# A change to a kernel

A Trainium2 kernel in Tile. Each change is traced through the code before it is run; then its result is given, and at the end why.

## The inputs

From the reference program:

~~~python
kernel_name = 'mk_pixart_seq_d1_seqx_r2_67aa4b'
~~~

The reference program's inputs, by name, type and shape:

~~~text
x: float32 [16, 1024, 512]
ctx_1024: float32 [16, 64, 512]
cond_1024: float32 [16, 512]
L0_xcond_Wq: float32 [512, 512]
L0_xcond_bq: float32 [512]
L0_xcond_Wkv: float32 [512, 1024]
L0_xcond_bkv: float32 [1024]
L0_xcond_Wp: float32 [512, 512]
L0_xcond_bp: float32 [512]
L0_xcond_Wss_q: float32 [512, 1024]
L0_xcond_bss_q: float32 [1024]
L0_xcond_Wss_kv: float32 [512, 1024]
L0_xcond_bss_kv: float32 [1024]
~~~

## The kernel

This version passes the check below. Parts that the changes do not touch are left out, as marked.

~~~python
import math
from contextlib import ExitStack
import concourse.bass as bass
import concourse.tile as tile
from concourse import mybir
from concourse._compat import with_exitstack
from concourse.masks import make_identity
F32 = mybir.dt.float32
AF = mybir.ActivationFunctionType
ALU = mybir.AluOpType
AX = mybir.AxisListType
PSUM = bass.MemoryType.PSUM
P = 128
EPS = 1e-5
@with_exitstack
def cross_attention_block(
    ctx: ExitStack,
    tc: tile.TileContext,
    x: bass.AP,
    context: bass.AP,
    cond: bass.AP,
    w_q: bass.AP,
# ... lines 23 to 28 left out
    b_ss_q: bass.AP,
    w_ss_kv: bass.AP,
    b_ss_kv: bass.AP,
    out: bass.AP,
):
    nc = tc.nc
    B, LQ, H = x.shape
    LKV = context.shape[1]
    NH = 16
    DH = H // NH
    NC = H // P
    HPC = P // DH
    TB = 512
    NT = TB // P
    BPB = LQ // TB
    NB = B * BPB
    NJ = TB // 32
    HK = LKV // 2
    SCALE = 1.0 / math.sqrt(DH)
    assert H == 512 and 2 * LKV == P and BPB == 2 and NC == 4 and HPC == 4 and B == 16
    const = ctx.enter_context(tc.tile_pool(name="const", bufs=1))
    xpool = ctx.enter_context(tc.tile_pool(name="xpool", bufs=2))
    hpool = ctx.enter_context(tc.tile_pool(name="hpool", bufs=1))
    qpool = ctx.enter_context(tc.tile_pool(name="qpool", bufs=2))
    big = ctx.enter_context(tc.tile_pool(name="big", bufs=1))
    rpool = ctx.enter_context(tc.tile_pool(name="rpool", bufs=1))
    opool = ctx.enter_context(tc.tile_pool(name="opool", bufs=1))
    kvpool = ctx.enter_context(tc.tile_pool(name="kvpool", bufs=1))
    wpool = ctx.enter_context(tc.tile_pool(name="wpool", bufs=1))
    dram = ctx.enter_context(tc.tile_pool(name="dram", bufs=2, space=bass.MemoryType.DRAM))
    small = ctx.enter_context(tc.tile_pool(name="small", bufs=3))
    ps_s = ctx.enter_context(tc.tile_pool(name="ps_s", bufs=2, space=PSUM))
    ps_m = ctx.enter_context(tc.tile_pool(name="ps_m", bufs=1, space=PSUM))
# ... lines 62 to 64 left out
    def bank(name, k=None):
        if k is None:
            k = ring.pop(0)
            ring.append(k)
        return ps_m.tile([P, TB], F32, tag=f"mm{k}", name=name)
    early = opool.tile([P, NC, TB], F32, tag="ot", name="early").rearrange("p c n -> p (c n)")
    room = [0]
    def early_tile(p, n):
        room[0] += n
        return early[:p, room[0] - n : room[0]]
# ... lines 75 to 77 left out
    def rows_of(a, i):
        b, s = divmod(i, BPB)
        return a[b, s * TB : (s + 1) * TB, :].rearrange("(t p) h -> p t h", p=P)
    GROUPS = {"A": 0, "B": 1}
    PER = B // len(GROUPS)
    def load_x(i, ts=None):
        t = x_tiles[i] if ts and ts[0] else xpool.tile([P, NT, H], F32, tag="x", name=f"x_{i}")
        if i in GROUPS:
            b = GROUPS[i] * PER
            rows = context[b : b + PER].rearrange("b k h -> (b k) h")
            src = rows.rearrange("(t p) h -> p t h", p=P)
        else:
            src = rows_of(x, i)
        if ts is None:
            nc.sync.dma_start(t, src)
        else:
            for k in ts:
                nc.sync.dma_start(t[:, k, :], src[:, k, :])
        x_tiles[i] = t
    def load_residual(i):
        tag = "r" if i < NB - 1 else "x"
        r = xpool.tile([P, NT, H], F32, tag=tag, name=f"r_{i}")
        nc.sync.dma_start(r, rows_of(x, i))
        r_tiles[i] = r
    w_ss = {}
    SS_HOMES = {
        ("kv", 0): (big, "big0"),
        ("kv", 1): (big, "big1"),
        ("q", 0): (rpool, "spread"),
        ("q", 1): (qpool, "wq"),
    }
    def load_scale_shift(name, w, j, h):
        if h == 0:
            pool, tag = SS_HOMES[name, j]
            w_ss[name, j] = pool.tile([P, NC, H], F32, tag=tag, name=f"wss_{name}_{j}")
        at = h * H + j * (H // 2)
        nc.sync.dma_start(
            w_ss[name, j][:, :, h * (H // 2) : (h + 1) * (H // 2)],
            w[:, at : at + H // 2].rearrange("(c p) o -> p c o", p=P),
        )
    NBR = 6 * NC
    brow = early_tile(NBR, P)
    def load_biases():
        at = 0
        for src, n in ((b_ss_q, 2 * NC), (b_ss_kv, 2 * NC), (b_q, NC), (b_kv[0:H], NC)):
            nc.gpsimd.dma_start(brow[at : at + n, :], src.rearrange("(r f) -> r f", f=P))
            at += n
    w_k_sb = big.tile([P, NC, H], F32, tag="big3", name="w_k_sb")
    wv_sums = xpool.tile([P, 4, NC // 2, H // 2], F32, tag="r", name="wv_sums")
    w_v_sb = xpool.tile([P, NC, H], F32, tag="r", name="w_v_sb")
    def load_context_weights(j, m, k):
        t = (w_k_sb, w_v_sb)[j]
        half = H // 2
        at = j * H + m * half
        nc.sync.dma_start(
            t[:, 2 * k : 2 * k + 2, m * half : (m + 1) * half],
            w_kv[k * half : (k + 1) * half, at : at + half].rearrange("(c p) o -> p c o", p=P),
        )
    w_q_sb = const.tile([P, NC, H], F32, name="w_q_sb")
    def load_query_weights():
        nc.sync.dma_start(w_q_sb, w_q.rearrange("(c p) o -> p c o", p=P))
    b_v_sb = opool.tile([P, H], F32, tag="s1", name="b_v_sb")
    def load_value_bias():
        b = b_kv[H : 2 * H].rearrange("(o h) -> o h", o=1)
        nc.sync.dma_start(b_v_sb, b.to_broadcast([P, H]))
    b_p_sb = const.tile([P, H], F32, name="b_p_sb")
    w_p_sb = const.tile([P, NC, H], F32, name="w_p_sb")
    def load_projection_bias():
        nc.sync.dma_start(b_p_sb, b_p.rearrange("(o h) -> o h", o=1).to_broadcast([P, H]))
    def load_projection():
        nc.sync.dma_start(w_p_sb, w_p.rearrange("(c p) o -> p c o", p=P))
    ident = const.tile([P, P], F32, name="ident")
    make_identity(nc, ident)
    load_biases()
    eps_sb = const.tile([P, 1], F32, name="eps_sb")
    nc.vector.memset(eps_sb, EPS)
    ln_half = const.tile([P, 1], F32, name="ln_half")
    nc.vector.memset(ln_half, -math.log(2.0))
    BW = 32
    WARM = 36
    silu_t = early_tile(P, NC * BW).rearrange("p (c b) -> p c b", c=NC)
    nc.vector.memset(silu_t, 0.0)
    pc = bank("pc", 0)
    for c in range(NC):
        nc.tensor.transpose(
            pc[:, c * B : (c + 1) * B], c_sb[:, c * P : (c + 1) * P], ident[:B, :B]
        )
    pcv = pc[:, : NC * B].rearrange("p (c b) -> p c b", c=NC)
    den = early_tile(P, NC * B).rearrange("p (c b) -> p c b", c=NC)
    nc.scalar.activation(den, pcv, AF.Exp, scale=-1.0)
    nc.vector.tensor_scalar_add(den, den, 1.0)
    nc.vector.reciprocal(den, den)
    nc.vector.tensor_tensor(silu_t[:, :, :B], pcv, den, ALU.mult)
    bias_t = const.tile([P, NBR], F32, name="bias_t")
    bq_t = bias_t[:, 4 * NC : 5 * NC]
    bk_t = bias_t[:, 5 * NC : 6 * NC]
    def biases():
        pb = bank("pb", 1)
        nc.tensor.transpose(pb[:, :NBR], brow, ident[:NBR, :NBR])
        nc.vector.tensor_copy(bias_t, pb[:, :NBR])
        ones = bias_t[:, : 4 * NC].rearrange("p (n h c) -> p n h c", n=2, h=2)[:, :, 0, :]
        nc.vector.tensor_scalar_add(ones, ones, 1.0)
    ss, pss_tiles = {}, {}
    spares = {}
    def spare(name, half):
        if half == 0:
            spares[name] = ps_s.tile([P, 2, TB], F32, tag="s", name=name)
        return spares[name][:, half, :]
    def scale_shift_rows(name, h, e):
        if h == 0 and e == 0:
            pss_tiles[name] = [bank(f"ps{k}_kv", 2 + k) if name == "kv" else spare("ss_q", k) for k in range(2)]
        pss = pss_tiles[name][0]
        for c in range(NC):
            for p in (2 * e, 2 * e + 1):
                nc.tensor.matmul(
                    pss[32 * p : 32 * p + 32, h * P : (h + 1) * P],
                    lhsT=silu_t[:, c, :],
                    rhs=w_ss[name, h][:, c, p * P : (p + 1) * P],
                    start=(c == 0),
                    stop=(c == NC - 1),
                    skip_group_check=True,
                )
    ssr = {}
    def scale_shift_taken(name, h, n=1):
        ssr[name, h] = early_tile(P, n * P)
        nc.vector.tensor_copy(ssr[name, h], pss_tiles[name][0][:, h * P : (h + n) * P])
    def scale_shift(name, off, h, n=1):
        rows = ssr.pop((name, h))
        pst = pss_tiles[name][1]
        if h == 0:
            ss[name] = const.tile([P, 2 * NC, BW], F32, name=f"ss_{name}")
        for k in range(n):
            j = h + k
            nc.tensor.transpose(
                pst[:, j * P : (j + 1) * P], rows[:, k * P : (k + 1) * P], ident
            )
        for j in range(h, h + n):
            both_ = ss[name].rearrange("p (e j c) b -> p e j c b", e=2, j=2)[:, :, j]
            bias = bias_t[:, off : off + 2 * NC].rearrange("p (e j c) -> p e j c", e=2, j=2)
            nc.vector.tensor_tensor(
                both_,
                pst[:, j * P : (j + 1) * P].rearrange("p (e c b) -> p e c b", e=2, c=2),
                bias[:, :, j].unsqueeze(3).to_broadcast([P, 2, 2, BW]),
                ALU.add,
            )
    def row_stats(mv, r):
        bs = small.tile([P, 6], F32, tag="bs", name="bs")
        nc.vector.bn_stats(bs, r)
        nc.vector.bn_aggr(mv, bs)
    def rstd_of(mv, n, apart):
        rstd = small.tile([P, 2, n], F32, tag="rstdq", name="rstdq")
        work = small.tile([P, 4, n], F32, tag="workq", name="workq")
        half, w, ve, minus = (work[:, k, :] for k in range(4))
        mean, var = mv[:, :, 0], mv[:, :, 1]
        nc.scalar.activation(half, var, AF.Ln, bias=eps_sb)
        nc.scalar.activation(half, half, AF.Exp, scale=-0.5, bias=ln_half)
        if apart:
            nc.scalar.activation(w, half, AF.Square, scale=2.0)
            nc.scalar.activation(ve, var, AF.Identity, bias=eps_sb)
            nc.scalar.mul(minus, mean, -1.0)
            nc.gpsimd.tensor_tensor(w, ve, w, ALU.mult)
            nc.gpsimd.tensor_scalar(w, w, -1.0, 3.0, ALU.mult, ALU.add)
            nc.gpsimd.tensor_tensor(rstd[:, 0, :], w, half, ALU.mult)
            nc.gpsimd.tensor_tensor(rstd[:, 1, :], rstd[:, 0, :], minus, ALU.mult)
        else:
            tt = nc.vector.scalar_tensor_tensor
            tt(w, half, -4.0, half, ALU.mult, ALU.mult)
            tt(w, var, EPS, w, ALU.add, ALU.mult)
            tt(rstd[:, 0, :], w, 3.0, half, ALU.add, ALU.mult)
            tt(rstd[:, 1, :], rstd[:, 0, :], -1.0, mean, ALU.mult, ALU.mult)
        return rstd
    q_mv, q_rstd = {}, {}
    def q_stats(i, ts=range(NT)):
        if ts[0] == 0:
            q_mv[i] = small.tile([P, NT, 2], F32, tag="mvq", name=f"mvq_{i}")
        for t in ts:
            row_stats(q_mv[i][:, t, :], x_tiles[i][:, t, :])
    def q_scale(i, h=None):
        if h is None:
            q_rstd[i] = rstd_of(q_mv.pop(i), NT, True)
        else:
            q_rstd[i, h] = rstd_of(q_mv[i][:, 2 * h : 2 * h + 2], 2, False)
    def normalise(dst, src, rstd, j):
        nc.scalar.activation(
            dst, src, AF.Identity, bias=rstd[:, 1, j : j + 1], scale=rstd[:, 0, j : j + 1]
        )
    def hidden(i, ts):
        for t in ts:
            row = x_tiles[i][:, t, :]
            if i != "A":
                normalise(row, row, q_rstd[i], t)
                continue
            rstd, j = q_rstd[i, t // 2], t % 2
            if j == 0:
                nc.vector.tensor_scalar(
                    row, row, rstd[:, 0, j : j + 1], rstd[:, 1, j : j + 1], ALU.mult, ALU.add
                )
            else:
                normalise(row, row, rstd, j)
    def residual(i, ts=range(NT)):
        for t in ts:
            nc.gpsimd.tensor_add(r_tiles[i][:, t, :], r_tiles[i][:, t, :], b_p_sb)
    k_tiles, v_tiles = {}, {}
    xt_tiles, qt_tiles, ht_tiles = {}, {}, {}
    def turn(i, ts):
        if ts[0] == 0:
            ht_tiles[i] = hpool.tile([P, 4, NC, NT, 32], F32, tag="ht", name=f"ht_{i}")
        for t in ts:
            nc.vector.transpose(
                ht_tiles[i][:, :, :, t, :].rearrange("p k c b -> p c k b"),
                x_tiles[i][:, t, :].rearrange("p (c k b) -> p c k b", c=NC, k=4),
            )
        if ts[-1] == NT - 1:
            x_tiles.pop(i)
    def features_tile(i):
        if i in GROUPS:
            pool, tag = (big, "big0") if i == "A" else (qpool, "vb")
            t = pool.tile([P, NC, TB], F32, tag=tag, name=f"xk_{i}", bufs=1)
        else:
            t = qpool.tile([P, 4, NC, NT * 32], F32, tag="xt", name=f"xt_{i}")
        xt_tiles[i] = t
        return t
    def move(i, two=False, ks=range(4)):
        if ks[0] == 0:
            features_tile(i)
        ht, xt = ht_tiles[i], xt_tiles[i]
        if ks[-1] == 3:
            ht_tiles.pop(i)
        for k in ks:
            for g in range(4):
                (nc.gpsimd if two and g % 2 else nc.sync).dma_start(
                    xt[32 * k : 32 * k + 32, g],
                    ht[32 * g : 32 * g + 32, k].rearrange("p c t b -> p c (t b)"),
                )
    def turned_features(i, t):
        if t == 0:
            features_tile(i)
        if t < 2:
            spares[i, t] = ps_s.tile([P, 2, TB], F32, tag="s", name=f"pxk_{i}_{t}")
        turned[i, t] = spares[i, t % 2][:, t // 2, :]
        for c in range(NC):
            nc.tensor.transpose(
                turned[i, t][:, c * P : (c + 1) * P], x_tiles[i][:, t, c * P : (c + 1) * P], ident
            )
        if t == NT - 1:
            x_tiles.pop(i)
    turned = {}
    def modulated(i, k, n, eng):
        t = 2 * n if eng is nc.vector else 2 * n + 1
        for c in (2 * k, 2 * k + 1):
            for j in range(2):
                b = GROUPS[i] * PER + 2 * t + j
                at = c * P + j * LKV
                src = turned[i, t][:, at : at + LKV]
                dst = xt_tiles[i][:, c, t * P + j * LKV : t * P + (j + 1) * LKV]
                scale = ss["kv"][:, c, b : b + 1]
                shift = ss["kv"][:, NC + c, b : b + 1]
                if eng is nc.vector:
                    eng.tensor_scalar(dst, src, scale, shift, ALU.mult, ALU.add)
                else:
                    eng.activation(dst, src, AF.Identity, scale=scale, bias=shift)
    pxt = []
    def turned_products():
        features_tile(0)
        pxt.extend(spare(f"pxt_{c // 2}", c % 2) for c in range(NC))
        for t in range(NT):
            for c in range(NC):
                nc.tensor.transpose(
                    pxt[c][:, t * P : (t + 1) * P], x_tiles[0][:, t, c * P : (c + 1) * P], ident
                )
        x_tiles.pop(0)
    def turned_scaled(c):
        nc.scalar.activation(
            xt_tiles[0][:, :, c].rearrange("p g (t b) -> p t g b", t=NT),
            pxt[c].rearrange("p (t g b) -> p t g b", t=NT, g=4),
            AF.Identity,
            scale=ss["q"][:, c, 0:1],
            bias=ss["q"][:, NC + c, 0:1],
        )
    def scale_features(i, cs=range(NC)):
        xt, b = xt_tiles[i], i // BPB
        for c in cs:
            nc.scalar.activation(
                xt[:, :, c, :],
                xt[:, :, c, :],
                AF.Identity,
                scale=ss["q"][:, c, b : b + 1],
                bias=ss["q"][:, NC + c, b : b + 1],
            )
    HO, HT, HC = H // 2, TB // 2, NC // 2
    wsums, xsums = {}, {}
    def column_half(w, m, k):
        return w[:, k * HC : (k + 1) * HC, m * HO : (m + 1) * HO]
    def column_sums(name, w, tile_, steps=range(4), eng=nc.gpsimd):
        t = wsums[name] = tile_
        for k in steps:
            a, b, op = (
                (column_half(w, 1, 0), column_half(w, 1, 1), ALU.add),
                (t[:, 0], column_half(w, 0, 0), ALU.subtract),
                (column_half(w, 0, 0), column_half(w, 1, 0), ALU.subtract),
                (column_half(w, 0, 1), t[:, 1], ALU.subtract),
            )[k]
            eng.tensor_tensor(t[:, k], a, b, op)
    def feature_half(i, k, n):
        if i in GROUPS:
            return xt_tiles[i][:, k * HC : (k + 1) * HC, n * HT : (n + 1) * HT]
        return xt_tiles[i][:, 2 * n : 2 * n + 2, k * HC : (k + 1) * HC, :]
    def feature_sums(i, eng=nc.gpsimd, steps=range(4)):
        if i in GROUPS:
            if i not in xsums:
                pool, tag = (big, "big1") if i == "A" else (opool, "ot")
                xsums[i] = pool.tile([P, 4, HC, HT], F32, tag=tag, name=f"xk_sums_{i}")
        else:
            if "q" not in xsums:
                xsums["q"] = qpool.tile([P, 4, 2, HC, P], F32, tag="wq", name="xt_sums")
            xsums[i] = xsums["q"]
        t = xsums[i]
        b12 = feature_half(i, 0, 1)
        for k in steps:
            dst, a, b = (
                (t[:, 0], feature_half(i, 1, 1), b12),
                (b12, b12, feature_half(i, 0, 0)),
                (t[:, 1], feature_half(i, 1, 1), b12),
                (t[:, 2], feature_half(i, 1, 0), t[:, 1]),
            )[k]
            eng.tensor_tensor(dst, a, b, ALU.subtract)
    CONTEXT_BANKS = {
        ("A", "k"): (0, 1),
# ... lines 406 to 410 left out
    def operands(i, name, n):
        w, ws, t = {"q": w_q_sb, "k": w_k_sb, "v": w_v_sb}[name], wsums.get(name), xsums.get(i)
        return {
            1: lambda: (column_half(w, 0, 0), feature_half(i, 0, 0)),
            2: lambda: (column_half(w, 0, 1), feature_half(i, 1, 0)),
            3: lambda: (ws[:, 3], feature_half(i, 1, 1)),
            4: lambda: (column_half(w, 1, 1), t[:, 2]),
            5: lambda: (ws[:, 0], feature_half(i, 0, 1)),
            6: lambda: (ws[:, 1], t[:, 1]),
            7: lambda: (ws[:, 2], t[:, 0]),
        }[n]()
    def seven(i, name, n, banks):
# ... lines 423 to 425 left out
        if new:
            qa[name, k] = bank(f"p{name}_{i}_{n}", banks[k])
        acc_ = qa[name, k]
        for m in range(2):
# ... lines 430 to 446 left out
    def seed(i, name, banks):
        qa[name, 1] = bank(f"p{name}_{i}_2", banks[1])
        nc.scalar.copy(qa[name, 1], qa[name, 0])
    OUTS = {1: (0, 0, 0), 2: (1, 0, 0), 6: (0, 1, 0), 7: (1, 1, 1), 3: (0, 0, 1)}
    ADDS = {2: (1, 0, 0), 5: (0, 1, 1), 4: (1, 1, 0)}
    def query_product(i, n):
        seven(i, "q", n, (0, 1))
    def query_seed(i):
        seed(i, "q", (0, 1))
    def places(dst, name, h, k, o):
        pq = qa[name, k][:, o % 2 * HT : (o % 2 + 1) * HT]
        dst = dst[:, o, :].rearrange("p (t g b) -> p g t b", t=NT, g=4)
        return (
            pq.rearrange("p (g t b) -> p g t b", g=2, t=NT),
            dst[:, 2 * h : 2 * h + 2],
        )
    def query_out(i, n):
        k, m, h = OUTS[n]
        if n == 2:
            qt_tiles[i] = qpool.tile([P, NC, TB], F32, tag="qt", name=f"qt_{i}", bufs=1)
        for o in (2 * m, 2 * m + 1):
            src, dst = places(qt_tiles[i], "q", h, k, o)
            nc.scalar.activation(dst, src, AF.Identity, bias=bq_t[:, o : o + 1])
    def query_added(i, n):
        k, m, h = ADDS[n]
        for o in (2, 3):
            src, dst = places(qt_tiles[i], "q", h, k, o)
            nc.vector.tensor_tensor(dst, src, dst, ALU.add)
    K_all = {g: kvpool.tile([P, NC, TB], F32, tag=f"K{g}", name=f"K_{g}") for g in GROUPS}
    V_all = {g: kvpool.tile([P, PER, 2, P], F32, tag=f"V{g}", name=f"V_{g}") for g in GROUPS}
# ... lines 477 to 480 left out
    def key_out(i, n):
        k, m, h = OUTS[n]
        for o in (2 * m, 2 * m + 1):
            src = qa["k", k][:, o % 2 * HT : (o % 2 + 1) * HT]
            dst = K_all[i][:, o, h * HT : (h + 1) * HT]
            nc.scalar.activation(dst, src, AF.Identity, bias=bk_t[:, o : o + 1])
    def key_added(i, n):
        k, m, h = ADDS[n]
        src = qa["k", k].rearrange("p (o n) -> p o n", o=2)
        dst = K_all[i][:, 2 * m : 2 * m + 2, h * HT : (h + 1) * HT]
        nc.vector.tensor_tensor(dst, src, dst, ALU.add)
    stages = {}
    def value_places(i, m, h, k):
        if i not in stages:
            stages[i] = wpool.tile([P, NT, H], F32, tag="WT", name=f"stage_{i}")
        dst = stages[i][:, 2 * h : 2 * h + 2, m * HO : (m + 1) * HO]
        return qa["v", k].rearrange("p (t f) -> p t f", t=2), dst
    def value_out(i, n):
        k, m, h = OUTS[n]
        src, dst = value_places(i, m, h, k)
        b = b_v_sb[:, m * HO : (m + 1) * HO]
        nc.vector.tensor_tensor(dst, src, b.unsqueeze(1).to_broadcast([P, 2, HO]), ALU.add)
    def value_added(i, n):
        k, m, h = ADDS[n]
        src, dst = value_places(i, m, h, k)
        nc.vector.tensor_tensor(dst, src, dst, ALU.add)
    def value_move(i, cs):
        alone = PER - 1 if i == "B" else None
        for c in cs:
            m = c // 2
            cols = slice(c * P, (c + 1) * P)
            for j in range(2):
                ts = list(range(NT))
                if alone is not None and alone % 2 == j:
                    ts.remove(alone // 2)
                nc.sync.dma_start(
                    V_all[i][64 * m : 64 * m + 64, 2 * ts[0] + j : 2 * ts[-1] + j + 1 : 2, c % 2, :],
                    stages[i][j * LKV : (j + 1) * LKV, ts[0] : ts[-1] + 1, cols],
                )
            for z in range(2 if alone is not None else 0):
                at = alone % 2 * LKV + z * HK
                nc.sync.dma_start(
                    V_all[i][32 * c : 32 * c + 32, alone, z, :],
                    stages[i][at : at + HK, alone // 2, cols],
                )
    def context_product(i, name, n):
        seven(i, name, n, CONTEXT_BANKS[i, name])
    def context_out(i, name, n):
        if i != "A" and n == 1:
            seed(i, name, CONTEXT_BANKS[i, name])
        elif n in OUTS and (i, n) != ("A", 2):
            (key_out if name == "k" else value_out)(i, n)
        else:
            (key_added if name == "k" else value_added)(i, n)
    def paired(i):
        return i < NB - 2
    s_tiles, m_tiles = {}, {}
    s_banks = {}
    def score_products(i, z):
        kt, qt = k_tiles[i // BPB], qt_tiles[i]
        pss = [ps_s.tile([P, 2, TB], F32, tag="s", name=f"ps_{i}_{z}_{e}") for e in range(2)]
# ... lines 542 to 551 left out
        if z == 0:
            m_tiles[i] = small.tile([P, 2, HPC, NJ], F32, tag="m2", name=f"m2_{i}")
        if i < NB - 1:
            pool, tag = big, f"big{i % 2 * 2 if z == 0 else 1}"
        else:
            pool, tag = ((hpool, "ht"), (qpool, "xt"))[z]
        s_tiles[i, z] = pool.tile([P, HPC, TB], F32, tag=tag, name=f"s_{i}_{z}")
        s_banks[i, z] = pss
    def maximum(i, z, e):
        nc.vector.tensor_reduce(
            m_tiles[i][:, z, 2 * e : 2 * e + 2, :],
            s_banks[i, z][e].rearrange("p r (j a) -> p r j a", a=32),
            AX.X,
            ALU.max,
            apply_transpose=True,
        )
    def copied(i, z, e):
        nc.scalar.copy(s_tiles[i, z][:, 2 * e : 2 * e + 2, :], s_banks[i, z][e])
    def scores(i, z, crossed=False):
        score_products(i, z)
        maximum(i, z, 0)
        copied(i, z, 1 if crossed else 0)
        maximum(i, z, 1)
        copied(i, z, 0 if crossed else 1)
    def both(dst, src, op):
        nc.vector.tensor_reduce(dst, src.rearrange("p z r j -> p (r j) z"), AX.X, op)
    def spread(i, src, name, other=False):
        if other:
            t = qpool.tile([P, 4, NC, NT * 32], F32, tag="xt", name=name)
            t = t.rearrange("p g c n -> p (g c n)")
        else:
            t = rpool.tile([P, HPC * TB], F32, tag="spread", name=name)
        nc.vector.transpose(t, src.unsqueeze(2).to_broadcast([P, HPC * NJ, 32]))
        return t.rearrange("p (r q) -> p r q", r=HPC)
    mb_tiles = {}
    def maxima(i):
        m = small.tile([P, HPC * NJ], F32, tag="m", name=f"m_{i}")
        both(m, m_tiles.pop(i), ALU.max)
        mb_tiles[i] = spread(i, m, f"mb_{i}", other=i == NB - 1)
    def subtract(i, eng=nc.gpsimd, zs=(0, 1)):
        for z in zs:
            eng.tensor_tensor(s_tiles[i, z], s_tiles[i, z], mb_tiles[i], ALU.subtract)
    l_tiles = {}
    raw_tiles = {}
    def weights(i, z):
        s = p = s_tiles[i, z]
        if z == 1 and paired(i):
            raw_tiles[i] = s
            p = s_tiles[i, z] = big.tile([P, HPC, TB], F32, tag="big3", name=f"p_{i}")
        nc.scalar.activation(p, s, AF.Exp, scale=SCALE)
    def swapped(i):
        for g in range(2):
            at = 64 * g
            nc.sync.dma_start(s_tiles[i, 1][at : at + 32], s_tiles[i, 0][at + 32 : at + 64])
    def again(i, g):
        at = 64 * g
        nc.scalar.activation(
            s_tiles[i, 0][at + 32 : at + 64], raw_tiles[i][at : at + 32], AF.Exp, scale=SCALE
        )
        if g == 1:
            raw_tiles.pop(i)
    def sums(i, z):
        if z == 0:
            l_tiles[i] = small.tile([P, 2, HPC, NJ], F32, tag="l2", name=f"l2_{i}", bufs=1)
        nc.vector.tensor_reduce(
            l_tiles[i][:, z],
            s_tiles[i, z].rearrange("p r (j a) -> p r j a", a=32),
            AX.X,
            ALU.add,
            apply_transpose=True,
        )
    vb_tiles = {}
    def inverse(i):
        v = small.tile([P, HPC * NJ], F32, tag="v", name=f"v_{i}")
        both(v, l_tiles.pop(i), ALU.add)
        nc.vector.reciprocal(v, v)
        vb_tiles[i] = spread(i, v, f"vb_{i}", other=i == NB - 1)
    def divide(i, eng=nc.gpsimd):
        vb = vb_tiles.pop(i)
        for z in range(2):
            eng.tensor_tensor(s_tiles[i, z], s_tiles[i, z], vb, ALU.mult)
    sum_tiles, lt_tiles, vt_rows = {}, {}, {}
    def total(i):
        if 0 < i < NB - 2:
            t = qpool.tile([P, HPC, TB], F32, tag="vb", name=f"sum_{i}", bufs=1)
        else:
            pool, tag = (xpool, "x") if i else (big, "big2")
            t = pool.tile([P, HPC, TB], F32, tag=tag, name=f"sum_{i}")
        nc.gpsimd.tensor_tensor(t, s_tiles[i, 0], s_tiles[i, 1], ALU.add)
        sum_tiles[i] = t
    def row_total(i):
        lt_tiles[i] = small.tile([P, HPC, NJ], F32, tag="lt", name=f"lt_{i}")
        nc.vector.tensor_reduce(
            lt_tiles[i],
            sum_tiles.pop(i).rearrange("p r (j a) -> p r j a", a=32),
            AX.X,
            ALU.add,
            apply_transpose=True,
        )
    def halves_total(i):
        lt_tiles[i] = small.tile([P, HPC, NJ], F32, tag="lt", name=f"lt_{i}")
        both(lt_tiles[i].rearrange("p r j -> p (r j)"), l_tiles.pop(i), ALU.add)
    def inverse_rows(i):
        lt = lt_tiles.pop(i)
        nc.vector.reciprocal(lt, lt)
        v = small.tile([P, NC, NJ], F32, tag="vr", name=f"vr_{i}")
        d = dram.tile([NC, 32, HPC, NJ], F32, tag="lt", name=f"ltd_{i}")
        nc.sync.dma_start(d.rearrange("c a r j -> (c a) r j"), lt)
        for r in range(HPC):
            nc.sync.dma_start(v[32 * r : 32 * r + 32], d[:, :, r, :].rearrange("c a j -> a c j"))
        vt_rows[i] = v
    def spread_rows(i):
        v = vt_rows.pop(i).rearrange("p c j -> p (c j)")
        t = qpool.tile([P, NC, TB], F32, tag="vb", name=f"vb_{i}", bufs=1)
        nc.vector.transpose(
            t.rearrange("p c q -> p (c q)"), v.unsqueeze(2).to_broadcast([P, NC * NJ, 32])
        )
        vb_tiles[i] = t
    def divided(i):
        vb = vb_tiles.pop(i)
        pool, tag = (big, "big2") if i == NB - 2 else (opool, "ot")
        ot = pool.tile([P, NC, TB], F32, tag=tag, name=f"ot_{i}")
        ot_tiles[i] = ot
        po = po_tiles.pop(i)
        for e in range(len(po)):
            if len(po) == NC:
                nc.vector.tensor_tensor(ot[:, e, :], po[e], vb[:, e, :], ALU.mult)
            else:
                cs = slice(2 * e, 2 * e + 2)
                nc.vector.tensor_tensor(ot[:, cs, :], po[e], vb[:, cs, :], ALU.mult)
    po_tiles, ot_tiles = {}, {}
    def mix(i, apart=True, ks=(None,) * NC):
        vt = v_tiles[i // BPB]
        if apart:
            pairs = [ps_s.tile([P, 2, TB], F32, tag="s", name=f"po_{i}_{e}") for e in range(2)]
            po = [pairs[c // 2][:, c % 2, :] for c in range(NC)]
            po_tiles[i] = pairs
        else:
            po = [bank(f"po_{i}_{c}", ks[c]) for c in range(NC)]
            po_tiles[i] = po
        for z in range(2):
            p = s_tiles.pop((i, z))
            if paired(i):
                for r in range(HPC):
                    for g in range(2):
# ... lines 697 to 703 left out
                        )
                continue
            for r in range(HPC):
                for c in range(NC):
# ... lines 708 to 715 left out
    def mixed(i, es=(0, 1)):
        if es[0] == 0:
            if i == NB - 2:
                ot = hpool.tile([P, 4, NC, NT, 32], F32, tag="ht", name=f"ot_{i}")
                ot_tiles[i] = ot.rearrange("p k c t b -> p k (c t b)")
            else:
                ot_tiles[i] = opool.tile([P, NC, TB], F32, tag="ot", name=f"ot_{i}")
        n = NC // len(po_tiles[i])
        for e in es:
            for c in range(2 * e, 2 * e + 2, n):
                dst = ot_tiles[i][:, c : c + n, :] if n > 1 else ot_tiles[i][:, c, :]
                nc.scalar.copy(dst, po_tiles[i][c // n])
    pp_tiles = {}
    def project(i, t, later=False):
        pp = bank(f"pp_{i}_{t}")
        for c in range(NC):
            nc.tensor.matmul(
# ... lines 733 to 741 left out
    def projected(i, t):
        r = r_tiles[i]
        nc.vector.tensor_add(r[:, t, :], pp_tiles.pop((i, t)), r[:, t, :])
        nc.sync.dma_start(rows_of(out, i)[:, t, :], r[:, t, :])
        if t == NT - 1:
            r_tiles.pop(i)
    wt = {}
    def half_weights(k, o):
        return w_p_sb[:, k * HC : (k + 1) * HC, o * HO : (o + 1) * HO]
    def weight_sums():
        tt = nc.gpsimd.tensor_tensor
        WT = wt[0] = wpool.tile([P, 4, HC, HO], F32, tag="WT", name="WT")
        tt(WT[:, 0], half_weights(0, 1), half_weights(1, 1), ALU.add)
        tt(WT[:, 1], WT[:, 0], half_weights(0, 0), ALU.subtract)
        tt(WT[:, 2], half_weights(0, 0), half_weights(0, 1), ALU.subtract)
        tt(WT[:, 3], half_weights(1, 0), WT[:, 1], ALU.subtract)
    b_first, b_second = b_p_sb[:, :HO], b_p_sb[:, HO:]
    b_diff = const.tile([P, HO], F32, name="b_diff")
    acc = {}
    def acc_bank(i, n):
        if n == 2 and i >= NB - 2:
            return 1 if i == NB - 2 else 3
        return (2 if n in (1, 6, 5, 3) else 3) - (2 if i == NB - 1 else 0)
    def biased(i, k):
        b = b_first if k == 2 else b_diff
        k = acc_bank(i, 1 if k == 2 else 7)
        acc[k] = bank(f"pp_{i}_{k}", k)
        b = b.unsqueeze(1).to_broadcast([P, 2, HO])
        nc.scalar.copy(acc[k].rearrange("p (t h) -> p t h", t=2), b)
    s1_tiles, s2_tiles = {}, {}
    def half_rows(i, m, k):
        return ot_tiles[i][:, k * HC : (k + 1) * HC, m * HT : (m + 1) * HT]
    def row_sums(i, n):
        tt = nc.gpsimd.tensor_tensor
        if n == 0:
            s1_tiles[i] = opool.tile([P, HC, HT], F32, tag="s1", name=f"s1_{i}")
            tt(s1_tiles[i], half_rows(i, 1, 0), half_rows(i, 0, 0), ALU.subtract)
            tt(half_rows(i, 1, 0), half_rows(i, 1, 1), half_rows(i, 1, 0), ALU.subtract)
        else:
            s2_tiles[i] = opool.tile([P, HC, HT], F32, tag="s2", name=f"s2_{i}")
            tt(s2_tiles[i], half_rows(i, 1, 1), s1_tiles[i], ALU.subtract)
            tt(half_rows(i, 0, 1), half_rows(i, 0, 1), s2_tiles[i], ALU.subtract)
    def product(i, n):
# ... lines 785 to 795 left out
        if n == 2:
            acc[k] = bank(f"pp_{i}_{n}", k)
        for t in range(2):
            for c in range(HC):
# ... lines 800 to 807 left out
    def added(i, n):
        m, o = {1: (0, 0), 2: (0, 0), 6: (0, 1), 7: (1, 1), 5: (1, 1), 4: (0, 1), 3: (1, 0)}[n]
        r = r_tiles[i][:, 2 * m : 2 * m + 2, o * HO : (o + 1) * HO]
        k = acc_bank(i, n)
        a = acc[k].rearrange("p (t h) -> p t h", t=2)
        if i == NB - 1:
            for ts in ((0,), (1,)) if n == 3 else ((0, 1),):
                ts = slice(ts[0], ts[-1] + 1)
                nc.vector.tensor_add(r[:, ts, :], a[:, ts, :], r[:, ts, :])
                if n in (2, 3, 4, 5):
                    dst = rows_of(out, i)[:, 2 * m : 2 * m + 2, o * HO : (o + 1) * HO]
                    nc.sync.dma_start(dst[:, ts, :], r[:, ts, :])
            return
        nc.vector.tensor_add(r, a, r)
        if n in (3, 4):
            nc.sync.dma_start(
                rows_of(out, i)[:, 2 * m : 2 * m + 2, :], r_tiles[i][:, 2 * m : 2 * m + 2, :]
            )
    w_k_sums = big.tile([P, 4, HC, HO], F32, tag="big2", name="w_k_sums")
    warm = bank("warm", 1)
    for _ in range(WARM):
        nc.tensor.transpose(warm[:, :P], ident, ident)
    load_x("A", (0,))
    load_x("A", (1,))
    load_scale_shift("kv", w_ss_kv, 0, 0)
    load_scale_shift("kv", w_ss_kv, 0, 1)
    load_context_weights(0, 0, 0)
    load_x("A", (2,))
    load_x("A", (3,))
    load_scale_shift("kv", w_ss_kv, 1, 0)
    load_scale_shift("kv", w_ss_kv, 1, 1)
    q_stats("A", (0,))
    q_stats("A", (1,))
    q_stats("A", (2,))
    q_stats("A", (3,))
    biases()
    scale_shift_rows("kv", 0, 0)
    scale_shift_rows("kv", 0, 1)
    q_scale("A", 0)
    q_scale("A", 1)
    hidden("A", (3,))
    hidden("A", (0,))
    hidden("A", (1,))
    turned_features("A", 0)
    load_context_weights(0, 1, 0)
    load_context_weights(0, 1, 1)
    turned_features("A", 1)
    load_context_weights(0, 0, 1)
    scale_shift_taken("kv", 0)
    hidden("A", (2,))
    turned_features("A", 2)
    turned_features("A", 3)
    column_sums("k", w_k_sb, w_k_sums, (0,))
    load_context_weights(1, 0, 0)
    load_context_weights(1, 0, 1)
    scale_shift("kv", 2 * NC, 0)
    load_x(0)
    scale_shift_rows("kv", 1, 0)
    scale_shift_rows("kv", 1, 1)
    column_sums("k", w_k_sb, w_k_sums, (2,))
    modulated("A", 0, 0, nc.scalar)
    modulated("A", 0, 0, nc.vector)
    scale_shift_taken("kv", 1)
    scale_shift("kv", 2 * NC, 1)
    modulated("A", 1, 1, nc.scalar)
    modulated("A", 1, 0, nc.vector)
    context_product("A", "k", 1)
    load_scale_shift("q", w_ss_q, 0, 0)
    load_scale_shift("q", w_ss_q, 0, 1)
    context_product("A", "v", 1)
    column_sums("k", w_k_sb, w_k_sums, (1,))
    modulated("A", 1, 0, nc.scalar)
    context_product("A", "k", 2)
    modulated("A", 0, 1, nc.vector)
    modulated("A", 1, 1, nc.vector)
    modulated("A", 0, 1, nc.scalar)
    context_out("A", "k", 1)
    feature_sums("A", nc.vector, (0,))
    context_product("A", "v", 2)
    feature_sums("A", nc.vector, (1,))
    context_out("A", "k", 2)
    q_stats(0, (0,))
    load_scale_shift("q", w_ss_q, 1, 0)
    load_scale_shift("q", w_ss_q, 1, 1)
    feature_sums("A", nc.vector, (2,))
    load_context_weights(1, 1, 0)
    load_context_weights(1, 1, 1)
    load_value_bias()
    q_stats(0, (1,))
    context_product("A", "k", 7)
    context_out("A", "k", 7)
    load_x("B")
    q_stats(0, (2,))
    q_stats(0, (3,))
    context_product("A", "k", 6)
    q_scale(0)
    scale_shift_rows("q", 0, 0)
    scale_shift_rows("q", 0, 1)
    column_sums("v", w_v_sb, wv_sums, (0,))
    column_sums("v", w_v_sb, wv_sums, (1,))
    hidden(0, (2,))
    hidden(0, (0,))
    scale_shift_rows("q", 1, 0)
    scale_shift_rows("q", 1, 1)
    feature_sums("A", nc.vector, (3,))
    scale_shift_taken("q", 0, 2)
    w_q_sums = qpool.tile([P, 4, HC, HO], F32, tag="wq", name="w_q_sums")
    context_product("A", "k", 4)
    load_query_weights()
    scale_shift("q", 0, 0, 2)
    hidden(0, (3,))
    hidden(0, (1,))
    load_x(1)
    turned_products()
    context_out("A", "v", 1)
    context_out("A", "k", 6)
    context_out("A", "v", 2)
    context_product("A", "k", 5)
    q_stats("B", (0,))
    q_stats("B", (1,))
    turned_scaled(1)
    column_sums("v", w_v_sb, wv_sums, (2,))
    turned_scaled(2)
    turned_scaled(3)
    column_sums("v", w_v_sb, wv_sums, (3,))
    q_stats("B", (2,))
    context_product("A", "v", 6)
    column_sums("k", w_k_sb, w_k_sums, (3,))
    q_stats("B", (3,))
    turned_scaled(0)
    context_product("A", "v", 7)
    context_out("A", "k", 4)
    feature_sums(0, nc.gpsimd, (0,))
    context_out("A", "k", 5)
    context_product("A", "k", 3)
    q_scale("B")
    hidden("B", (0,))
    context_out("A", "v", 7)
    hidden("B", (1,))
    feature_sums(0, nc.gpsimd, (1,))
    context_out("A", "v", 6)
    hidden("B", (3,))
    turned_features("B", 0)
    modulated("B", 0, 0, nc.vector)
    q_stats(1, (0,))
    column_sums("q", w_q_sb, w_q_sums, (2,))
    turned_features("B", 1)
    context_out("A", "k", 3)
    column_sums("q", w_q_sb, w_q_sums, (0,))
    q_stats(1, (1,))
    hidden("B", (2,))
    context_product("A", "v", 5)
    q_stats(1, (2,))
    feature_sums(0, nc.gpsimd, (2,))
    turned_features("B", 2)
    q_stats(1, (3,))
    modulated("B", 0, 0, nc.scalar)
    context_out("A", "v", 5)
    modulated("B", 1, 0, nc.scalar)
    load_projection()
    query_product(0, 1)
    load_projection_bias()
    turned_features("B", 3)
    q_scale(1)
    query_seed(0)
    hidden(1, (0,))
    hidden(1, (1,))
    hidden(1, (2,))
    hidden(1, (3,))
    modulated("B", 1, 1, nc.vector)
    context_product("A", "v", 4)
    column_sums("q", w_q_sb, w_q_sums, (1,))
    context_product("A", "v", 3)
    modulated("B", 0, 1, nc.scalar)
    modulated("B", 0, 1, nc.vector)
    turn(1, (0,))
    turn(1, (1,))
    turn(1, (2,))
    column_sums("q", w_q_sb, w_q_sums, (3,))
    feature_sums(0, nc.gpsimd, (3,))
    query_product(0, 2)
    turn(1, (3,))
    query_out(0, 2)
    context_out("A", "v", 3)
    load_x(2)
    q_stats(2, (0,))
    q_stats(2, (1,))
    move(1, two=True, ks=(0,))
    q_stats(2, (2,))
    modulated("B", 1, 1, nc.scalar)
    move(1, two=True, ks=(1,))
    move(1, two=True, ks=(2,))
    feature_sums("B", nc.gpsimd, (0,))
    query_product(0, 6)
    context_product("B", "k", 1)
    move(1, two=True, ks=(3,))
    query_out(0, 6)
    q_stats(2, (3,))
    q_scale(2)
    query_product(0, 7)
    query_out(0, 7)
    context_out("A", "v", 4)
    context_out("B", "k", 1)
    query_product(0, 5)
    load_x(3)
# ... lines 1013 to 1015 left out
    hidden(2, (1,))
    scale_features(1, (3,))
    query_added(0, 5)
    query_product(0, 3)
    hidden(2, (3,))
    modulated("B", 1, 0, nc.vector)
    turn(2, (0,))
    query_added(0, 4)
    feature_sums("B", nc.gpsimd, (1,))
    query_out(0, 3)
    scale_features(1, (2,))
    feature_sums("B", nc.gpsimd, (2,))
    context_product("B", "k", 6)
    scale_features(1, (0,))
    load_x(4)
    turn(2, (1,))
    turn(2, (2,))
    turn(2, (3,))
    scale_features(1, (1,))
    move(2, ks=(0,))
    move(2, ks=(1,))
# ... lines 1037 to 1044 left out
    q_stats(3, (2,))
    context_out("B", "k", 6)
    query_product(1, 1)
    feature_sums(1, nc.gpsimd, (0,))
    feature_sums(1, nc.gpsimd, (1,))
    feature_sums("B", nc.gpsimd, (3,))
    context_product("B", "k", 2)
    query_seed(1)
    feature_sums(1, nc.gpsimd, (2,))
    context_out("B", "k", 2)
    q_stats(3, (3,))
    q_scale(3)
    score_products(0, 1)
    move(2, ks=(3,))
    query_product(1, 2)
    context_product("B", "k", 7)
    hidden(3, (1,))
    query_product(1, 6)
    context_product("B", "k", 5)
    maximum(0, 1, 0)
    feature_sums(1, nc.gpsimd, (3,))
    maximum(0, 1, 1)
    maxima(0)
# ... lines 1068 to 1082 left out
    turn(3, (1,))
    context_out("B", "k", 7)
    subtract(0, zs=(1,))
    query_out(1, 7)
    value_move("A", (0,))
    query_product(1, 5)
    query_added(1, 5)
    context_product("B", "k", 4)
    context_out("B", "k", 5)
    scale_features(2, (0,))
    scale_features(2, (1,))
    turn(3, (2,))
    weights(0, 0)
    query_product(1, 3)
    context_product("B", "k", 3)
    query_product(1, 4)
    load_x(5)
# ... lines 1100 to 1102 left out
    q_stats(4, (2,))
    context_out("B", "k", 3)
    context_out("B", "k", 4)
    query_added(1, 4)
    move(3, ks=(1,))
    query_out(1, 3)
    scale_features(2, (3,))
    move(3, ks=(2,))
    q_stats(4, (3,))
    context_product("B", "v", 1)
    total(0)
    scale_features(2, (2,))
    score_products(1, 0)
    context_out("B", "v", 1)
    feature_sums(2, nc.gpsimd, (0,))
    query_product(2, 1)
    row_total(0)
    context_product("B", "v", 2)
    swapped(0)
    q_scale(4)
    feature_sums(2, nc.gpsimd, (1,))
    feature_sums(2, nc.gpsimd, (2,))
    maximum(1, 0, 0)
    hidden(4, (0,))
    hidden(4, (1,))
    context_product("B", "v", 6)
    context_out("B", "v", 2)
    maximum(1, 0, 1)
    context_out("B", "v", 6)
    query_seed(2)
    copied(1, 0, 0)
    copied(1, 0, 1)
    move(3, ks=(3,))
    context_product("B", "v", 7)
    context_out("B", "v", 7)
    feature_sums(2, nc.gpsimd, (3,))
    again(0, 0)
    score_products(1, 1)
    scale_features(3, (3,))
    inverse_rows(0)
    context_product("B", "v", 5)
    scale_features(3, (1,))
    maximum(1, 1, 0)
    nc.gpsimd.tensor_tensor(b_diff, b_second, b_first, ALU.subtract)
    maximum(1, 1, 1)
    maxima(1)
    context_product("B", "v", 4)
    context_out("B", "v", 5)
    query_product(2, 6)
    context_out("B", "v", 4)
    load_residual(0)
    value_move("B", (3,))
# ... lines 1155 to 1163 left out
    copied(1, 1, 0)
    context_product("B", "v", 3)
    spread_rows(0)
    context_out("B", "v", 3)
    query_out(2, 2)
    query_out(2, 6)
# ... lines 1170 to 1177 left out
    weights(1, 1)
    scale_features(3, (0,))
    divided(0)
    biased(0, 2)
# ... lines 1182 to 1198 left out
    move(4, ks=(0,))
    scale_features(3, (2,))
    swapped(1)
    move(4, ks=(1,))
# ... lines 1203 to 1210 left out
    weight_sums()
    feature_sums(3, nc.gpsimd, (0,))
    q_stats(5, (3,))
    copied(2, 0, 0)
    score_products(2, 1)
    row_total(1)
    query_seed(3)
    q_scale(5)
    biased(0, 3)
    query_product(3, 2)
# ... lines 1221 to 1224 left out
    query_out(3, 2)
    feature_sums(3, nc.gpsimd, (1,))
    move(4, ks=(3,))
    added(0, 6)
# ... lines 1229 to 1233 left out
    again(1, 1)
    feature_sums(3, nc.gpsimd, (2,))
    inverse_rows(1)
    added(0, 5)
# ... lines 1238 to 1241 left out
    copied(2, 1, 0)
    feature_sums(3, nc.gpsimd, (3,))
    copied(2, 1, 1)
    hidden(5, (1,))
# ... lines 1246 to 1251 left out
    hidden(5, (3,))
    scale_features(4, (3,))
    added(0, 4)
    query_product(3, 6)
# ... lines 1256 to 1269 left out
    query_product(3, 5)
    scale_features(4, (2,))
    product(1, 1)
    total(2)
    query_added(3, 5)
    scale_features(4, (1,))
    query_added(3, 4)
    added(1, 1)
# ... lines 1278 to 1281 left out
    q_stats(6, (2,))
    scale_features(4, (0,))
    q_stats(6, (3,))
    move(5, ks=(0,))
# ... lines 1286 to 1288 left out
    query_out(3, 3)
    feature_sums(4, nc.gpsimd, (0,))
    feature_sums(4, nc.gpsimd, (1,))
    row_total(2)
    inverse_rows(2)
    load_residual(2)
    feature_sums(4, nc.gpsimd, (2,))
    feature_sums(4, nc.gpsimd, (3,))
    move(5, ks=(2,))
# ... lines 1298 to 1492 left out
_INS = [
# ... lines 1494 to 1507 left out
_OUTS = [((16, 1024, 512), "float32")]
def kernel(**inputs):
# ... lines 1510 to 1516 left out
    for name in _INS:
        a = _np.ascontiguousarray(inputs[name])
        arrays[f"in_{name}_dram"] = a
        args.append(nc.dram_tensor(f"in_{name}_dram", a.shape, _mybir.dt.from_np(a.dtype), kind="ExternalInput").ap())
    for i, (shape, dtype) in enumerate(_OUTS):
        dt = _mybir.dt.from_np(_np.dtype(dtype))
        args.append(nc.dram_tensor(f"out_{i}_dram", shape, dt, kind="ExternalOutput").ap())
# ... lines 1524 to 1528 left out
~~~

## The check

Each version is built for the chip and then run in the instruction-level simulator with its race detector on. The run must end, and the outputs must be finite and agree with the reference within bounds. A version can fail by a data race, a semaphore race, a deadlock, NaN or inf, wrong values, a read of memory that it has not written, or a refusal by the build. The simulator fills memory that was never written with NaN and refuses most reads of bytes that still belong to an earlier tile. Tile gives a tile its slot at its first write; tiles of one tag take their slots in the order in which the code first writes them, while other ready work may be reordered; a deadlock over slots is found when the kernel is built. The race detector takes semaphore waits and drains, with what follows from them, as order. Queue order serves between TensorE's matmuls and transposes, except in the row-tile case below; on another engine it does not order a compute instruction's write after an earlier compute instruction's read, whatever the distance. It also counts as data races, when nothing orders them, two engines on one PSUM bank and 32-partition quadrant, reads included; two matmuls from different row tiles of one tiling mode into one bank and quadrant; and two Pool instructions in which different Q7 cores both read or both write the same 16 partitions, the cores being counted from each operand's start partition. A wait on an engine's compute instruction covers its earlier compute instructions. Most reads of SBUF or PSUM bytes last written under another tensor's name are refused, padding included.

## Change 1, to the kernel above

~~~diff
--- before.py
+++ after.py
@@ -185,7 +185,11 @@
         return spares[name][:, half, :]
     def scale_shift_rows(name, h, e):
         if h == 0 and e == 0:
-            pss_tiles[name] = [bank(f"ps{k}_kv", 2 + k) if name == "kv" else spare("ss_q", k) for k in range(2)]
+            if name == "kv":
+                both_rows = bank("ps_kv", 3)
+                pss_tiles[name] = [both_rows[:, k * 2 * P : (k + 1) * 2 * P] for k in range(2)]
+            else:
+                pss_tiles[name] = [spare("ss_q", k) for k in range(2)]
         pss = pss_tiles[name][0]
         for c in range(NC):
             for p in (2 * e, 2 * e + 1):
@@ -261,19 +265,16 @@
         nc.scalar.activation(
             dst, src, AF.Identity, bias=rstd[:, 1, j : j + 1], scale=rstd[:, 0, j : j + 1]
         )
-    def hidden(i, ts):
+    def hidden(i, ts, eng=None):
         for t in ts:
             row = x_tiles[i][:, t, :]
-            if i != "A":
-                normalise(row, row, q_rstd[i], t)
-                continue
-            rstd, j = q_rstd[i, t // 2], t % 2
-            if j == 0:
-                nc.vector.tensor_scalar(
+            rstd, j = (q_rstd[i, t // 2], t % 2) if i == "A" else (q_rstd[i], t)
+            if eng in (None, nc.scalar):
+                normalise(row, row, rstd, j)
+            else:
+                eng.tensor_scalar(
                     row, row, rstd[:, 0, j : j + 1], rstd[:, 1, j : j + 1], ALU.mult, ALU.add
                 )
-            else:
-                normalise(row, row, rstd, j)
     def residual(i, ts=range(NT)):
         for t in ts:
             nc.gpsimd.tensor_add(r_tiles[i][:, t, :], r_tiles[i][:, t, :], b_p_sb)
@@ -354,16 +355,14 @@
             scale=ss["q"][:, c, 0:1],
             bias=ss["q"][:, NC + c, 0:1],
         )
-    def scale_features(i, cs=range(NC)):
+    def scale_features(i, cs=range(NC), eng=None):
         xt, b = xt_tiles[i], i // BPB
         for c in cs:
-            nc.scalar.activation(
-                xt[:, :, c, :],
-                xt[:, :, c, :],
-                AF.Identity,
-                scale=ss["q"][:, c, b : b + 1],
-                bias=ss["q"][:, NC + c, b : b + 1],
-            )
+            t, scale, shift = xt[:, :, c, :], ss["q"][:, c, b : b + 1], ss["q"][:, NC + c, b : b + 1]
+            if eng in (None, nc.scalar):
+                nc.scalar.activation(t, t, AF.Identity, scale=scale, bias=shift)
+            else:
+                eng.tensor_scalar(t, t, scale, shift, ALU.mult, ALU.add)
     HO, HT, HC = H // 2, TB // 2, NC // 2
     wsums, xsums = {}, {}
     def column_half(w, m, k):
@@ -832,67 +831,68 @@
     load_scale_shift("kv", w_ss_kv, 0, 0)
     load_scale_shift("kv", w_ss_kv, 0, 1)
     load_context_weights(0, 0, 0)
+    load_context_weights(1, 0, 0)
+    load_scale_shift("kv", w_ss_kv, 1, 0)
+    load_scale_shift("kv", w_ss_kv, 1, 1)
     load_x("A", (2,))
     load_x("A", (3,))
-    load_scale_shift("kv", w_ss_kv, 1, 0)
-    load_scale_shift("kv", w_ss_kv, 1, 1)
+    load_context_weights(0, 0, 1)
+    load_context_weights(0, 1, 0)
+    load_context_weights(1, 0, 1)
+    load_context_weights(0, 1, 1)
+    load_context_weights(1, 1, 0)
+    load_context_weights(1, 1, 1)
+    load_value_bias()
     q_stats("A", (0,))
     q_stats("A", (1,))
+    q_scale("A", 0)
+    scale_shift_rows("kv", 0, 0)
+    biases()
+    hidden("A", (0,), nc.vector)
+    hidden("A", (1,))
+    scale_shift_rows("kv", 0, 1)
+    scale_shift_taken("kv", 0)
+    turned_features("A", 0)
+    scale_shift("kv", 2 * NC, 0)
+    turned_features("A", 1)
+    modulated("A", 0, 0, nc.scalar)
+    modulated("A", 0, 0, nc.vector)
+    context_product("A", "k", 1)
     q_stats("A", (2,))
     q_stats("A", (3,))
-    biases()
-    scale_shift_rows("kv", 0, 0)
-    scale_shift_rows("kv", 0, 1)
-    q_scale("A", 0)
     q_scale("A", 1)
+    scale_shift_rows("kv", 1, 0)
+    scale_shift_rows("kv", 1, 1)
+    scale_shift_taken("kv", 1)
+    context_product("A", "v", 1)
+    scale_shift("kv", 2 * NC, 1)
     hidden("A", (3,))
-    hidden("A", (0,))
-    hidden("A", (1,))
-    turned_features("A", 0)
-    load_context_weights(0, 1, 0)
-    load_context_weights(0, 1, 1)
-    turned_features("A", 1)
-    load_context_weights(0, 0, 1)
-    scale_shift_taken("kv", 0)
-    hidden("A", (2,))
+    modulated("A", 1, 0, nc.vector)
+    modulated("A", 1, 0, nc.scalar)
+    hidden("A", (2,), nc.vector)
     turned_features("A", 2)
     turned_features("A", 3)
+    context_product("A", "k", 2)
+    context_product("A", "v", 2)
+    column_sums("k", w_k_sb, w_k_sums, (2,))
+    modulated("A", 0, 1, nc.scalar)
+    modulated("A", 0, 1, nc.vector)
+    modulated("A", 1, 1, nc.vector)
+    modulated("A", 1, 1, nc.scalar)
+    feature_sums("A", nc.vector, (0,))
+    context_out("A", "k", 1)
+    context_out("A", "v", 1)
+    context_out("A", "k", 2)
     column_sums("k", w_k_sb, w_k_sums, (0,))
-    load_context_weights(1, 0, 0)
-    load_context_weights(1, 0, 1)
-    scale_shift("kv", 2 * NC, 0)
     load_x(0)
-    scale_shift_rows("kv", 1, 0)
-    scale_shift_rows("kv", 1, 1)
-    column_sums("k", w_k_sb, w_k_sums, (2,))
-    modulated("A", 0, 0, nc.scalar)
-    modulated("A", 0, 0, nc.vector)
-    scale_shift_taken("kv", 1)
-    scale_shift("kv", 2 * NC, 1)
-    modulated("A", 1, 1, nc.scalar)
-    modulated("A", 1, 0, nc.vector)
-    context_product("A", "k", 1)
     load_scale_shift("q", w_ss_q, 0, 0)
     load_scale_shift("q", w_ss_q, 0, 1)
-    context_product("A", "v", 1)
     column_sums("k", w_k_sb, w_k_sums, (1,))
-    modulated("A", 1, 0, nc.scalar)
-    context_product("A", "k", 2)
-    modulated("A", 0, 1, nc.vector)
-    modulated("A", 1, 1, nc.vector)
-    modulated("A", 0, 1, nc.scalar)
-    context_out("A", "k", 1)
-    feature_sums("A", nc.vector, (0,))
-    context_product("A", "v", 2)
     feature_sums("A", nc.vector, (1,))
-    context_out("A", "k", 2)
     q_stats(0, (0,))
     load_scale_shift("q", w_ss_q, 1, 0)
     load_scale_shift("q", w_ss_q, 1, 1)
     feature_sums("A", nc.vector, (2,))
-    load_context_weights(1, 1, 0)
-    load_context_weights(1, 1, 1)
-    load_value_bias()
     q_stats(0, (1,))
     context_product("A", "k", 7)
     context_out("A", "k", 7)
@@ -919,7 +919,6 @@
     hidden(0, (1,))
     load_x(1)
     turned_products()
-    context_out("A", "v", 1)
     context_out("A", "k", 6)
     context_out("A", "v", 2)
     context_product("A", "k", 5)
~~~

### Trace

1. The hunks in order.
   - `scale_shift_rows`: the "kv" pair goes from banks 2 and 3 (tags mm2, mm3) to two halves of one tile `ps_kv` in mm3, columns 0:256 and 256:512. "q" is unchanged.
   - `hidden`: gains `eng`; the default becomes ScalarE, also for "A" with even j.
   - `scale_features`: gains `eng`; the default is as before.
   - Main sequence: context weight and `b_v_sb` loads come earlier. "A" is processed in two token halves, products 1 and 2 move up, and `context_out("A", "v", 1)` moves up.
   - Last hunk: the old `context_out("A", "v", 1)` is removed.

2. Do the columns of the shared bank overlap? `pss = pss_tiles[name][0]` is columns 0:256; h=0 writes 0:128 and h=1 writes 128:256. `pst` is 256:512, and `pst[:, j * P : (j + 1) * P]` puts j=0 at bank columns 256:384 and j=1 at 384:512. The tile is 512 fp32, exactly one 2 KiB bank. The four regions are disjoint.

3. Can one start flag destroy another group's partial sum? The Trainium skill's PSUM page says that a first matmul clears the written-bits, not the data, over the whole bank and the quadrants written. First trip, h=0, e=0: c=0 starts p=0 (partitions 0:32) and p=1 (32:64), and c=1..3 accumulate. Those are different quadrants, so neither clears the other. e=1 uses quadrants 2 and 3. The danger would be a transpose into columns 256:512 between c=0 and c=3 of an open group, since it covers all four quadrants.

4. Can scheduling put a transpose there? The rows of h=0 are read by `nc.vector.tensor_copy(ssr[name, h], ...)`, and the transposes of j=0 take `ssr`, so they follow all 16 matmuls. The rows of h=1 come after the `tensor_tensor` of `scale_shift("kv", 2 * NC, 0)`, which reads the same bank on VectorE. Tile serializes two engines on one bank of one tile, so those matmuls wait for that read, which itself needs the transposes. Then `scale_shift_taken("kv", 1)` stands before the last transposes. The chain is rows 0, copy, transpose 0, add, rows 1, copy, transpose 1, add. No group is open when a transpose runs.

5. Does a later clear harm values still to be read? Only bits are cleared; columns 256:384 have been consumed by then, and `ss["kv"]` is in SBUF. The copy at h=0 reads columns 0:128 on all 128 partitions, written by p=0..3. The matmuls use `silu_t[:, c, :]` with K=128, so no second row tile arises. PE against VectorE on bank 3 is ordered by the serialization of step 4, one tile being involved.

6. Slot order of the mm tags. mm0: `pc`, then the k product 1 bank. mm1: `warm`, `pb`, then k product 2; `biases()` still precedes it. `CONTEXT_BANKS` prints `("A", "k"): (0, 1)`; the v entry is left out. New code issues `context_product("A", "v", 1)` before `scale_shift("kv", 2 * NC, 1)`, whose transposes still write mm3. Would that be a slot cycle? It would be if v's first bank were 3. The old code kept kv in 2 and 3 and began v only after kv was finished. If v is (2, 3), v 1 takes mm2, now free, and v 2 takes mm3 after `ps_kv`'s last read. This is a place where an unprinted line decides.

7. Is `ss["kv"]` written where it is read? Layout (e j c): h=0 fills indices 0, 1, 4, 5; h=1 fills 2, 3, 6, 7. `modulated("A", 0, 0, ...)` uses c=0,1, so scale 0,1 and shift 4,5, after h=0. `modulated("A", 1, 0, ...)` uses 2,3 and 6,7 and stands after `scale_shift(..., 1)`. `biases()` writes `bias_t` before either call.

8. Statistics. `q_scale("A", 0)` reads `q_mv["A"][:, 0:2]` after `q_stats` of 0 and 1; `q_scale("A", 1)` reads 2:4 after 2 and 3. `hidden("A", (0,), nc.vector)` takes j=0 of half 0, `(1,)` takes j=1 on ScalarE, `(3,)` j=1 and `(2,)` j=0 of half 1. Every row is normalised once, before its `turned_features`. For other i, `rstd, j = q_rstd[i], t` matches the former call.

9. Operands of the products.
   - k 1 reads `column_half(w, 0, 0)`, written by `load_context_weights(0, 0, 0)`, and `feature_half("A", 0, 0)`: chunks 0,1, tokens 0:256. Scalar writes t=1 (128:256) and vector t=0 (0:128), both before it.
   - v 1 needs `load_context_weights(1, 0, 0)`, present.
   - k 2 and v 2 read chunks 2,3 of tokens 0:256, from the two `modulated("A", 1, 0, ...)` calls, with weights (0, 0, 1) and (1, 0, 1).

   All eight weight quarters are loaded exactly once.

10. Sums. `column_sums` step 2 needs w_k quarters m=0,k=0 and m=1,k=0; step 0 needs m=1 with both k; all precede. Step 1 reads `t[:, 0]` after step 0. `feature_sums("A", nc.vector, (0,))` reads tokens 256:512, written by the four `modulated(..., 1, ...)` calls just before. Step 1 overwrites b12 only after step 0 has used it; Tile orders the overlap.

11. Slots in SBUF. `xk_A` takes big0, whose earlier holder `wss_kv_0` is last read by `scale_shift_rows("kv", 0, 1)`, before the first `modulated`. `xk_sums_A` takes big1 after `scale_shift_rows("kv", 1, 1)`. Tag "x" keeps the order A, 0, B, 1. Tag "r" has two slots for `w_v_sb` and `wv_sums`. The `ps_s` tiles of "A" are the first two, with t=2,3 in their second banks, ahead of `ss_q`. `early_tile` sums are unchanged.

12. The moved output. `value_out("A", 1)` reads the v bank after v 1, and `b_v_sb` after `load_value_bias()`. It is the first write of `stage_A` in tag WT, ahead of `stage_B` and `WT`. `value_added` for n=2 still follows it, and v 6, which goes on in the same bank, comes later still. Key outputs keep the order 1, 2, 7. Most lines of `seven` are left out, but each accumulator's product and output order is unchanged.

13. Legality: `tensor_scalar` on VectorE with two fp32 `[P, 1]` scalars, in place over one row, is the form used before. No printed call passes an engine to `scale_features`.

14. Weighing. No fault follows from printed lines. The riskiest access is the matmul of `scale_shift_rows("kv", 1, 0)` into the bank that also holds the transposes; it is closed by VectorE's `tensor_tensor` read in `scale_shift` and by the copy into `ssr`. The residual doubt is v's unprinted bank order, which would appear as a deadlock. The forecast is a pass.

Verdict before the run: it passes the check (chance of passing: 86 in 100).

### Result

The version passed the check.

## Why change 1 passed

A near version read memory that it had not written, or went out of bounds:

~~~text
RuntimeError: Attempt to read data for sbuf tensor b_v_sb_102 (id: 11) accessed memory that's uninitialized
~~~

From that version to this one:

~~~diff
--- before.py
+++ after.py
@@ -843,4 +843,5 @@
     load_context_weights(1, 1, 0)
     load_context_weights(1, 1, 1)
+    load_value_bias()
     q_stats("A", (0,))
     q_stats("A", (1,))
@@ -893,5 +894,4 @@
     load_scale_shift("q", w_ss_q, 1, 1)
     feature_sums("A", nc.vector, (2,))
-    load_value_bias()
     q_stats(0, (1,))
     context_product("A", "k", 7)
~~~

The easiest place to break is the early value output. `context_out("A", "v", 1)` calls `value_out`, whose `tensor_tensor` adds `b_v_sb[:, m * HO : (m + 1) * HO]`, so the bias must be loaded above it in the code. The change moves this output from after `turned_products()` to just after `context_out("A", "k", 1)`. In the passing version `load_value_bias()` moved too, to right after `load_context_weights(1, 1, 1)`. The DMA is therefore the first access to `b_v_sb`, and Tile makes the VectorE read wait for it.

The near version left `load_value_bias()` below `feature_sums("A", nc.vector, (2,))`, which stands after the moved output. Its first recorded access was then a read, with no writer to wait for, and the message names the tensor: `b_v_sb_102`, uninitialized. In the kernel before the change the load stood at that same late place and was safe, because the output came later still.

The rule has two sources. From the code and the language of Tile: dependencies follow the order in which accesses are written. From the message: a read of never-written bytes, like this one by VectorE, is refused.

The shared bank `ps_kv` also holds, since copies and adds on VectorE separate its matmul groups from the transposes.

On a chip. No chip run of this version is shown, and a pass in the simulator leaves that open.

The trace in hindsight. The forecast was right. Step 12 decided it: `value_out("A", 1)` reads "`b_v_sb` after `load_value_bias()`", which is exactly the line the near version lacked at that place. Step 14 ranked the shared PSUM bank as riskiest instead; steps 2 to 4 close that bank from printed lines. The counts hold on recount: eight weight quarters, indices 0, 1, 4, 5, and four disjoint regions of 128 columns. Step 6 rested on the left-out entry of `CONTEXT_BANKS`, and step 12's remark that v 6 goes on in the same bank on left-out lines of `seven`. The pass settles step 6's doubt about a slot deadlock.

To carry over. When a change moves a consumer earlier in a Tile kernel, list every operand it reads, small bias tiles included, and check that each load stands above the new place in the code.
